# A change to a kernel

A Trainium2 kernel in Tile. Each change is traced through the code before it is run; then its result is given, and at the end why.

## The inputs

From the reference program:

~~~python
kernel_name = 'mk_cond_resid_d2_seqx_r2_08221c'
_drawn_inputs = setup_inputs
def setup_inputs(seed: int=0):
    np.random.seed(seed)
    _w = jnp.asarray
    def _rec_inputs():
        import jax
        import jax.numpy as jnp
        _rk = jax.random.key(seed)
        x = -0.0003929 + 0.9999 * jax.random.normal(jax.random.fold_in(_rk, 1), (4, 1024, 1024), jnp.float32)
        _lenS = 1024 - jax.random.randint(jax.random.fold_in(_rk, 7), (4,), 0, max(1, 1024 // 4) + 1, jnp.int32)
        _lenS2 = 1024 - jax.random.randint(jax.random.fold_in(_rk, 8), (4,), 0, max(1, 1024 // 4) + 1, jnp.int32)
        cond_2048 = 0.00782532 + 1.00527 * jax.random.normal(jax.random.fold_in(_rk, 11), (4, 1024), jnp.float32)
        return (x, cond_2048)
    x, cond_2048 = _rec_inputs()
    def _L0_cond_setup():
        import jax, jax.numpy as jnp
        import numpy as np
        HEADS = 16
        EPS = 1e-06
        def _rms_norm(x, g):
            xf = x.astype(jnp.float32)
            y = xf * jax.lax.rsqrt(jnp.mean(xf * xf, axis=-1, keepdims=True) + EPS)
            return y.astype(x.dtype) * g
        key = jax.random.key(seed)
        ks = jax.random.split(key, 6)
        b, n, dim, emb_dim = (4, 1024, 1024, 1024)
        d_head = dim // HEADS
        return {'x': jax.random.normal(ks[0], (b, n, dim), jnp.float32), 'emb': jax.random.normal(ks[1], (b, 1, emb_dim), jnp.float32), 'W_emb': jax.random.normal(ks[2], (emb_dim, 2 * dim), jnp.float32) * emb_dim ** (-0.5), 'b_emb': jnp.zeros((2 * dim,), jnp.float32), 'g_norm': jnp.ones((dim,), jnp.float32), 'W_qkv': jax.random.normal(ks[3], (dim, 3 * dim), jnp.float32) * dim ** (-0.5), 'g_q': jnp.ones((d_head,), jnp.float32), 'g_k': jnp.ones((d_head,), jnp.float32), 'W_out': jax.random.normal(ks[4], (dim, dim), jnp.float32) * dim ** (-0.5)}
    _L0_cond_all = _L0_cond_setup()
    _L0_cond_in = {k: v for k, v in _L0_cond_all.items() if k in ('W_emb', 'b_emb', 'g_norm', 'W_qkv', 'g_q', 'g_k', 'W_out')}
    del _L0_cond_all
    def _L1_cond_setup():
        import jax, jax.numpy as jnp
        import numpy as np
        key = jax.random.key(seed)
        k1, k2, k3 = jax.random.split(key, 3)
        B, L, D, K = (4, 2048, 1024, 4)
        x = jax.random.normal(k1, (B, L, D), dtype=jnp.float32)
        w = jax.random.normal(k2, (K, 1, D), dtype=jnp.float32) * 0.1
        b = jax.random.normal(k3, (D,), dtype=jnp.float32) * 0.1
        return {'x': x, 'w': w, 'b': b}
    _L1_cond_all = _L1_cond_setup()
    _L1_cond_in = {k: v for k, v in _L1_cond_all.items() if k in ('b',)}
    del _L1_cond_all
    return {'x': x, 'cond_2048': cond_2048, 'L0_cond_W_emb': _L0_cond_in['W_emb'], 'L0_cond_b_emb': _L0_cond_in['b_emb'], 'L0_cond_g_norm': _L0_cond_in['g_norm'], 'L0_cond_W_qkv': _L0_cond_in['W_qkv'], 'L0_cond_g_q': _L0_cond_in['g_q'], 'L0_cond_g_k': _L0_cond_in['g_k'], 'L0_cond_W_out': _L0_cond_in['W_out'], 'L1_cond_b': _L1_cond_in['b']}
def setup_inputs(seed=0):
    import zlib
    import numpy as np
    out = dict(_drawn_inputs(seed))
    spreads = {'L0_cond_b_emb': (0.0, 0.1),
     'L0_cond_g_norm': (1.0, 0.578),
     'L0_cond_g_q': (1.0, 0.6),
     'L0_cond_g_k': (1.0, 0.6)}
    factors = {}
    for name, (base, spread) in spreads.items():
        noise = np.random.default_rng([zlib.crc32(name.encode()), seed]).standard_normal(out[name].shape)
        drawn = base * np.exp(spread * noise) if base else spread * noise
        out[name] = jnp.asarray(drawn.astype(out[name].dtype))
    for name, factor in factors.items():
        out[name] = (out[name] * factor).astype(out[name].dtype)
    return out
~~~

## The kernel

This version passes the check below. Lines that stand in the diff are not repeated here, as marked.

~~~python
import math
from contextlib import ExitStack
import concourse.bass as bass
import concourse.tile as tile
from concourse import mybir
from concourse.masks import make_identity
from concourse._compat import with_exitstack
F32 = mybir.dt.float32
AF = mybir.ActivationFunctionType
ALU = mybir.AluOpType
AX = mybir.AxisListType
P = 128
HEADS = 16
EPS = 1e-06
@with_exitstack
def kernel_body(
    ctx: ExitStack,
    tc: tile.TileContext,
    x: bass.AP,
    cond: bass.AP,
    w_emb: bass.AP,
    b_emb: bass.AP,
    g_norm: bass.AP,
    w_qkv: bass.AP,
    g_q: bass.AP,
    g_k: bass.AP,
    w_out: bass.AP,
    conv_b: bass.AP,
    out: bass.AP,
):
    nc = tc.nc
    B, N, DIM = x.shape
    D = DIM // HEADS
    NJ = DIM // P
    NT = N // P
    HN = N // 2
# ... lines 37 to 52 stand in the diff
        turn[0] ^= 1
        if turn[0]:
            nc.scalar.copy(dst, src)
        else:
# ... lines 57 to 66 stand in the diff
    rows = const.tile([NR, P], F32, name="rows")
    nc.sync.dma_start(rows[R_COND:R_G, :], cond.rearrange("k (j p) -> (k j) p", p=P))
    nc.sync.dma_start(rows[R_G:R_CB, :], g_norm.rearrange("(j p) -> j p", p=P))
    nc.sync.dma_start(rows[R_CB:R_BE, :], conv_b.rearrange("(j p) -> j p", p=P))
    nc.sync.dma_start(rows[R_BE:R_GQ, :], b_emb.rearrange("(j p) -> j p", p=P))
    for i, g in enumerate((g_q, g_k)):
        for h in range(2):
            nc.sync.dma_start(rows[R_GQ + i : R_GQ + i + 1, h * D : (h + 1) * D], g.rearrange("(o d) -> o d", o=1))
    cols_ps = ps_t.tile([P, 512], F32, tag="t", name="cols_ps")
    nc.tensor.transpose(cols_ps[:, :NR], rows, ident[:NR, :NR])
    cols = const.tile([P, NR], F32, name="cols")
    nc.vector.tensor_copy(cols, cols_ps[:, :NR])
# ... lines 79 to 91 stand in the diff
                mod_ps[:, c, :], we[:, k, :], condT[:, k, :], start=(k == 0), stop=(k == NJ - 1)
            )
    mod = const.tile([P, 2 * NJ, B], F32, name="mod")
    nc.vector.tensor_add(
        mod, mod_ps, cols[:, R_BE:R_GQ].unsqueeze(2).to_broadcast([P, 2 * NJ, B])
    )
    gain = const.tile([P, NJ, B], F32, name="gain")
    nc.vector.scalar_tensor_tensor(
        gain,
        mod[:, :NJ, :],
        1.0,
        cols[:, R_G:R_CB].unsqueeze(2).to_broadcast([P, NJ, B]),
        ALU.add,
        ALU.mult,
    )
# ... lines 107 to 416 stand in the diff
    "L0_cond_W_emb",
    "L0_cond_b_emb",
    "L0_cond_g_norm",
    "L0_cond_W_qkv",
    "L0_cond_g_q",
    "L0_cond_g_k",
    "L0_cond_W_out",
    "L1_cond_b",
]
_OUTS = [((4, 1024, 1024), "float32")]
def kernel(**inputs):
    import numpy as _np
    import concourse.bacc as _bacc
    import concourse.tile as _tile
    from concourse import mybir as _mybir
    from concourse.bass_utils import run_bass_kernel_spmd as _run
    nc = _bacc.Bacc("TRN2", target_bir_lowering=False, num_devices=1)
    arrays, args = {}, []
    for name in _INS:
        a = _np.ascontiguousarray(inputs[name])
        arrays[f"in_{name}_dram"] = a
        args.append(nc.dram_tensor(f"in_{name}_dram", a.shape, _mybir.dt.from_np(a.dtype), kind="ExternalInput").ap())
    for i, (shape, dtype) in enumerate(_OUTS):
        dt = _mybir.dt.from_np(_np.dtype(dtype))
        args.append(nc.dram_tensor(f"out_{i}_dram", shape, dt, kind="ExternalOutput").ap())
    with _tile.TileContext(nc) as tc:
        kernel_body(tc, *args)
    r = _run(nc, [arrays], core_ids=[0])
    return r.results[0]["out_0_dram"]
~~~

## The check

Each version is built for the chip and then run in the instruction-level simulator with its race detector on. The run must end, and the outputs must be finite and agree with the reference within bounds. A version can fail by a data race, a semaphore race, a deadlock, NaN or inf, wrong values, a read of memory that it has not written, or a refusal by the build. The simulator fills memory that was never written with NaN and refuses most reads of bytes that still belong to an earlier tile. Tile gives a tile its slot at its first write; tiles of one tag take their slots in the order in which the code first writes them, while other ready work may be reordered; a deadlock over slots is found when the kernel is built.

## Change 1, to the kernel above

~~~diff
--- before.py
+++ after.py
@@ -37,16 +37,17 @@
     HT = NT // 2
     TAPS = cond.shape[0]
     PAD = TAPS - 1
-    QG = 2
-    NQG = NT // QG
+    W3 = 3 * P
+    KH = NJ // 2
     assert 2 * D == P and HN == 512 and B == TAPS
     const = ctx.enter_context(tc.tile_pool(name="const", bufs=1))
     wpool = ctx.enter_context(tc.tile_pool(name="wpool", bufs=1))
     apool = ctx.enter_context(tc.tile_pool(name="apool", bufs=1))
-    small = ctx.enter_context(tc.tile_pool(name="small", bufs=4))
+    small = ctx.enter_context(tc.tile_pool(name="small", bufs=2))
     ps_s = ctx.enter_context(tc.tile_pool(name="ps_s", bufs=2, space=bass.MemoryType.PSUM))
-    ps_t = ctx.enter_context(tc.tile_pool(name="ps_t", bufs=2, space=bass.MemoryType.PSUM))
     ps_m = ctx.enter_context(tc.tile_pool(name="ps_m", bufs=2, space=bass.MemoryType.PSUM))
+    ps_a = ctx.enter_context(tc.tile_pool(name="ps_a", bufs=1, space=bass.MemoryType.PSUM))
+    ps_t = ctx.enter_context(tc.tile_pool(name="ps_t", bufs=1, space=bass.MemoryType.PSUM))
     ctx.enter_context(tc.manual_schedule(engines={mybir.EngineType.PE}))
     turn = [0]
     def evacuate(dst, src):
@@ -57,10 +58,8 @@
             nc.vector.tensor_copy(dst, src)
     ident = const.tile([P, P], F32, name="ident")
     make_identity(nc, ident)
-    headmean = const.tile([P, 2], F32, name="headmean")
-    nc.vector.memset(headmean, 0.0)
-    nc.vector.memset(headmean[0:D, 0:1], 1.0 / D)
-    nc.vector.memset(headmean[D:P, 1:2], 1.0 / D)
+    ones = const.tile([P, D], F32, name="ones")
+    nc.vector.memset(ones, 1.0)
     R_COND, R_G, R_CB, R_BE = 0, TAPS * NJ, (TAPS + 1) * NJ, (TAPS + 2) * NJ
     R_GQ = R_BE + 2 * NJ
     NR = R_GQ + 2
@@ -79,13 +78,21 @@
     condT = const.tile([P, NJ, B], F32, name="condT")
     nc.vector.tensor_copy(condT, cols[:, R_COND:R_G].rearrange("p (b j) -> p j b", j=NJ))
     gqk = const.tile([P, 1], F32, name="gqk")
-    nc.vector.tensor_mul(gqk, cols[:, R_GQ : R_GQ + 1], cols[:, R_GQ + 1 : R_GQ + 2])
+    nc.vector.scalar_tensor_tensor(
+        gqk,
+        cols[:, R_GQ : R_GQ + 1],
+        1.0 / math.sqrt(D),
+        cols[:, R_GQ + 1 : R_GQ + 2],
+        ALU.mult,
+        ALU.mult,
+    )
     tap_self = const.tile([P, NJ], F32, name="tap_self")
     nc.vector.tensor_scalar_add(tap_self, cols[:, R_COND + PAD * NJ : R_G], 1.0)
+    halo = const.tile([P, NJ, PAD], F32, name="halo")
     mod_ps = ps_m.tile([P, 512], F32, tag="m", name="mod_ps")
     mod_ps = mod_ps[:, : 2 * NJ * B].rearrange("p (c b) -> p c b", b=B)
     for c in range(2 * NJ):
-        we = wpool.tile([P, NJ, P], F32, tag="w", name=f"we_{c}", bufs=4)
+        we = apool.tile([P, NJ, P], F32, tag="sp", name=f"we_{c}", bufs=10)
         nc.sync.dma_start(we, w_emb[:, c * P : (c + 1) * P].rearrange("(k p) d -> p k d", p=P))
         for k in range(NJ):
             nc.tensor.matmul(
@@ -107,310 +114,347 @@
     def rsqrt_(t):
         nc.scalar.activation(t, t, AF.Sqrt)
         nc.vector.reciprocal(t, t)
-    def norm_units(b, half, xnT):
-        xts = []
-        rn = small.tile([P, HT], F32, tag="rn", name=f"rn_{b}_{half}", bufs=2)
-        def load():
-            ss = small.tile([P, HT, 2], F32, tag="ss", name=f"ss_{b}_{half}", bufs=2)
-            for i in range(HT):
-                t0 = (half * HT + i) * P
-                xt = apool.tile([P, DIM], F32, tag="x", name=f"xt_{b}_{half}_{i}", bufs=5)
-                nc.sync.dma_start(xt, x[b, t0 : t0 + P, :])
+    class Quarter:
+        def __init__(self, b, q, xnT):
+            self.b, self.q, self.xnT = b, q, xnT
+        def load(self):
+            b, q = self.b, self.q
+            ss = small.tile([P, 2, 2], F32, tag="ss", name=f"ss_{b}_{q}")
+            rn = small.tile([P, 2], F32, tag="rn", name=f"rn_{b}_{q}")
+            self.xt = {}
+            for i in range(2):
+                t0 = (2 * q + i) * P
                 for g in range(2):
-                    sq = apool.tile([P, HN], F32, tag="sq", name=f"xsq_{b}_{half}_{i}_{g}", bufs=2)
-                    nc.scalar.activation(
-                        sq, xt[:, g * HN : (g + 1) * HN], AF.Square, accum_out=ss[:, i, g : g + 1]
-                    )
-                xts.append(xt)
+                    xt = apool.tile([P, HN], F32, tag="x", name=f"xt_{b}_{q}_{i}_{g}", bufs=9)
+                    nc.sync.dma_start(xt, x[b, t0 : t0 + P, g * HN : (g + 1) * HN])
+                    sq = apool.tile([P, HN], F32, tag="x", name=f"xsq_{b}_{q}_{i}_{g}", bufs=9)
+                    nc.scalar.activation(sq, xt, AF.Square, accum_out=ss[:, i, g : g + 1])
+                    self.xt[i, g] = xt
             nc.vector.tensor_add(rn, ss[:, :, 0], ss[:, :, 1])
             nc.vector.tensor_scalar(rn, rn, 1.0 / DIM, EPS, ALU.mult, ALU.add)
             rsqrt_(rn)
-            for i in range(HT):
-                nc.vector.tensor_scalar_mul(xts[i], xts[i], rn[:, i : i + 1])
-        def chunks(js):
-            for j in js:
-                tp = ps_t.tile([P, 512], F32, tag="t", name=f"xtp_{b}_{half}_{j}")
+            for i in range(2):
+                for g in range(2):
+                    nc.vector.tensor_scalar_mul(self.xt[i, g], self.xt[i, g], rn[:, i : i + 1])
+        def chunks(self, g):
+            b, q = self.b, self.q
+            tp = ps_s.tile([P, 4, 2 * P], F32, tag="s", name=f"xtp_{b}_{q}_{g}")
+            for jj in range(4):
+                for i in range(2):
+                    nc.tensor.transpose(
+                        tp[:, jj, i * P : (i + 1) * P], self.xt[i, g][:, jj * P : (jj + 1) * P], ident
+                    )
+            for jj in range(4):
+                j = 4 * g + jj
+                dst = self.xnT[:, j, q * 2 * P : (q + 1) * 2 * P]
+                s, t = gain[:, j, b : b + 1], mod[:, NJ + j, b : b + 1]
+                if jj // 2:
+                    nc.scalar.activation(dst, tp[:, jj, :], AF.Identity, bias=t, scale=s)
+                else:
+                    nc.vector.tensor_scalar(dst, tp[:, jj, :], s, t, ALU.mult, ALU.add)
+    class Pair:
+        def __init__(self, b, c):
+            self.b, self.c = b, c
+            self.qk = {}
+        def load(self):
+            b, c = self.b, self.c
+            self.w = []
+            for kh in range(2):
+                w = wpool.tile([P, KH, W3], F32, tag="w", name=f"w_{b}_{c}_{kh}", bufs=3)
+                for s in range(3):
+                    col = s * DIM + c * P
+                    nc.sync.dma_start(
+                        w[:, :, s * P : (s + 1) * P],
+                        w_qkv[kh * HN : (kh + 1) * HN, col : col + P].rearrange("(k p) d -> p k d", p=P),
+                    )
+                self.w.append(w)
+        def begin(self):
+            b, c = self.b, self.c
+            self.v = apool.tile([P, NT, P], F32, tag="v", name=f"v_{b}_{c}", bufs=3)
+            self.qT = apool.tile([P, N], F32, tag="qT", name=f"qT_{b}_{c}", bufs=2)
+            self.kT = apool.tile([P, N], F32, tag="kT", name=f"kT_{b}_{c}", bufs=2)
+        def project(self, t):
+            b, c = self.b, self.c
+            pm = ps_m.tile([P, 512], F32, tag="m", name=f"pqkv_{b}_{c}_{t}")
+            for k in range(NJ):
+                nc.tensor.matmul(
+                    pm[:, :W3],
+                    xn[b][:, k, t * P : (t + 1) * P],
+                    self.w[k // KH][:, k % KH, :],
+                    start=(k == 0),
+                    stop=(k == NJ - 1),
+                )
+            g = t // HT
+            if t % HT == 0:
+                self.qk[g] = apool.tile([P, HT, 2 * P], F32, tag="qk", name=f"qk_{b}_{c}_{g}", bufs=2)
+            nc.scalar.copy(self.qk[g][:, t % HT, :], pm[:, : 2 * P])
+            nc.vector.tensor_copy(self.v[:, t, :], pm[:, 2 * P : W3])
+            if t % HT == HT - 1:
+                self.normalize(g)
+        def normalize(self, g):
+            b, c = self.b, self.c
+            qk = self.qk[g].rearrange("p t (h d) -> p (t h) d", d=D)
+            ms = small.tile([P, 4 * HT], F32, tag="ms", name=f"ms_{b}_{c}_{g}")
+            for i in range(2):
+                sq = apool.tile([P, 2 * HT, D], F32, tag="x", name=f"sq_{b}_{c}_{g}_{i}", bufs=9)
+                part = qk[:, 2 * HT * i : 2 * HT * (i + 1), :]
+                nc.gpsimd.tensor_tensor(sq, part, part, ALU.mult)
+                nc.vector.tensor_reduce(ms[:, 2 * HT * i : 2 * HT * (i + 1)], sq, AX.X, ALU.add)
+            nc.vector.tensor_scalar(ms, ms, 1.0 / D, EPS, ALU.mult, ALU.add)
+            rsqrt_(ms)
+            nc.vector.tensor_mul(qk, qk, ms.unsqueeze(2).to_broadcast([P, 4 * HT, D]))
+        def transposes(self, g):
+            b, c = self.b, self.c
+            cols_ = slice(g * HN, (g + 1) * HN)
+            for s, dst in ((1, self.kT), (0, self.qT)):
+                tp = ps_t.tile([P, 512], F32, tag="t", name=f"qkt_{b}_{c}_{g}_{s}")
                 for i in range(HT):
                     nc.tensor.transpose(
-                        tp[:, i * P : (i + 1) * P], xts[i][:, j * P : (j + 1) * P], ident
+                        tp[:, i * P : (i + 1) * P], self.qk[g][:, i, s * P : (s + 1) * P], ident
                     )
-                dst = xnT[:, j, half * HN : (half + 1) * HN]
-                s, t = gain[:, j, b : b + 1], mod[:, NJ + j, b : b + 1]
-                if j % 2:
-                    nc.scalar.activation(dst, tp, AF.Identity, bias=t, scale=s)
+                if s:
+                    nc.vector.tensor_scalar_mul(dst[:, cols_], tp, gqk)
                 else:
-                    nc.vector.tensor_scalar(dst, tp, s, t, ALU.mult, ALU.add)
-        return [load, lambda: chunks(range(NJ // 2)), lambda: chunks(range(NJ // 2, NJ))]
-    class Pair:
-        pass
-    def qk_units(b, c, xnT, pr):
-        pr.ms = small.tile([P, 2, NT, 2], F32, tag="ms", name=f"ms_{b}_{c}", bufs=2)
-        pr.qscale = small.tile([P, NT, 2], F32, tag="qscale", name=f"qscale_{b}_{c}", bufs=2)
-        pr.t = [
-            apool.tile([P, N], F32, tag=tag, name=f"{tag}_{b}_{c}", bufs=2) for tag in ("qT", "kT")
-        ]
-        ws = []
-        def load():
-            for s in range(2):
-                w = wpool.tile([P, NJ, P], F32, tag="w", name=f"w_{b}_{c}_{s}", bufs=4)
-                col = s * DIM + c * P
-                nc.sync.dma_start(w, w_qkv[:, col : col + P].rearrange("(k p) d -> p k d", p=P))
-                ws.append(w)
-        def project(s, half):
-            cols_ = slice(half * HN, (half + 1) * HN)
-            pm = ps_m.tile([P, 512], F32, tag="m", name=f"pqk_{b}_{c}_{s}_{half}")
-            for k in range(NJ):
+                    nc.scalar.copy(dst[:, cols_], tp)
+    class Unit:
+        def __init__(self, pr, half):
+            self.pr, self.half = pr, half
+            self.name = f"{pr.b}_{pr.c}_{half}"
+            self.sp = []
+        def scores(self, kts):
+            pr = self.pr
+            for kt in kts:
+                ps = ps_s.tile([P, 2, HN], F32, tag="s", name=f"s_{self.name}_{kt}")
+                for h in range(2):
+                    nc.tensor.matmul(
+                        ps[:, h, :],
+                        pr.kT[h * D : (h + 1) * D, kt * P : (kt + 1) * P],
+                        pr.qT[h * D : (h + 1) * D, self.half * HN : (self.half + 1) * HN],
+                        start=True,
+                        stop=True,
+                    )
+                sp = apool.tile([P, 2, HN], F32, tag="sp", name=f"sp_{self.name}_{kt}", bufs=10)
+                nc.scalar.copy(sp, ps)
+                self.sp.append(sp)
+                if kt == 1:
+                    self.mx = apool.tile([P, 2, HN], F32, tag="mx", name=f"mx_{self.name}", bufs=1)
+                if kt:
+                    nc.vector.tensor_max(self.mx, self.mx if kt > 1 else self.sp[0], sp)
+        def maximum(self):
+            tp = ps_s.tile([P, 2 * HT, P], F32, tag="s", name=f"mxt_{self.name}")
+            mx = self.mx.rearrange("p h (t q) -> p (h t) q", q=P)
+            for i in range(2 * HT):
+                nc.tensor.transpose(tp[:, i, :], mx[:, i, :], ident)
+            self.m = small.tile([P, 2 * HT], F32, tag="m", name=f"m_{self.name}")
+            nc.vector.tensor_reduce(self.m, tp, AX.X, ALU.max)
+        def softmax(self):
+            mb = ps_s.tile([P, 2 * HT, P], F32, tag="s", name=f"mb_{self.name}")
+            for i in range(2 * HT):
+                nc.tensor.transpose(mb[:, i, :], self.m[:, i : i + 1].to_broadcast([P, P]), ident)
+            mb = mb.rearrange("p (h t) q -> p h (t q)", h=2)
+            self.sum = apool.tile([P, 2, HN], F32, tag="sum", name=f"sum_{self.name}", bufs=1)
+            for kt in range(NT):
+                sp = self.sp[kt]
+                nc.vector.tensor_sub(sp, sp, mb)
+                nc.scalar.activation(sp, sp, AF.Exp)
+                if kt:
+                    nc.gpsimd.tensor_tensor(self.sum, self.sum if kt > 1 else self.sp[0], sp, ALU.add)
+        def values(self, kts):
+            if kts[0] == 0:
+                self.pav = ps_a.tile([P, HN], F32, tag="a", name=f"pav_{self.name}")
+            for kt in kts:
+                for h in range(2):
+                    nc.tensor.matmul(
+                        self.pav[h * D : (h + 1) * D, :],
+                        self.pr.v[:, kt, h * D : (h + 1) * D],
+                        self.sp[kt][:, h, :],
+                        start=(kt == 0),
+                        stop=(kt == NT - 1),
+                    )
+        def finish(self):
+            b, c = self.pr.b, self.pr.c
+            tot = ps_t.tile([P, HN], F32, tag="t", name=f"tot_{self.name}")
+            for h in range(2):
                 nc.tensor.matmul(
-                    pm, ws[s][:, k, :], xnT[:, k, cols_], start=(k == 0), stop=(k == NJ - 1)
-                )
-            sq = apool.tile([P, HN], F32, tag="sq", name=f"sq_{b}_{c}_{s}_{half}", bufs=2)
-            nc.scalar.activation(sq, pm, AF.Square)
-            if s == 0:
-                nc.vector.tensor_copy(pr.t[0][:, cols_], pm)
-            else:
-                nc.vector.tensor_scalar_mul(pr.t[1][:, cols_], pm, gqk)
-            mt = ps_t.tile([P, 512], F32, tag="t", name=f"mt_{b}_{c}_{s}_{half}")
+                    tot[h * D : (h + 1) * D, :], ones, self.sum[:, h, :], start=True, stop=True
+                )
+            rec = apool.tile([P, HN], F32, tag="rec", name=f"rec_{self.name}", bufs=1)
+            nc.vector.reciprocal(rec, tot)
+            if self.half == 0:
+                oTs[b, c] = apool.tile([P, N], F32, tag="oT", name=f"oT_{b}_{c}", bufs=9)
+            nc.vector.tensor_mul(oTs[b, c][:, self.half * HN : (self.half + 1) * HN], self.pav, rec)
+    class Out:
+        def __init__(self, b, j, half):
+            self.b, self.j, self.half = b, j, half
+            self.name = f"{b}_{j}_{half}"
+        def load(self):
+            b, j, half = self.b, self.j, self.half
+            js = slice(j * P, (j + 1) * P)
+            self.w = []
+            for kh in range(2):
+                w = wpool.tile([P, KH, P], F32, tag="wo", name=f"wo_{self.name}_{kh}", bufs=3)
+                nc.sync.dma_start(w, w_out[kh * HN : (kh + 1) * HN, js].rearrange("(k p) d -> p k d", p=P))
+                self.w.append(w)
+            d = self.w[j // KH][:, j % KH, :]
+            nc.vector.tensor_add(d, d, ident)
+            self.xc = apool.tile([P, HT, P], F32, tag="x", name=f"xc_{self.name}", bufs=9)
+            nc.sync.dma_start(
+                self.xc, x[b, half * HN : (half + 1) * HN, js].rearrange("(t p) d -> p t d", p=P)
+            )
+        def product(self, kh):
+            b, j, half = self.b, self.j, self.half
+            if kh == 0:
+                self.pm = ps_m.tile([P, 512], F32, tag="m", name=f"po_{self.name}")
+            for k in range(kh * KH, (kh + 1) * KH):
+                nc.tensor.matmul(
+                    self.pm,
+                    self.w[kh][:, k % KH, :],
+                    oTs[b, k][:, half * HN : (half + 1) * HN],
+                    start=(k == 0),
+                    stop=False,
+                )
+            if kh == 0:
+                return
             for i in range(HT):
                 nc.tensor.matmul(
-                    mt[:, 2 * i : 2 * i + 2], sq[:, i * P : (i + 1) * P], headmean, start=True, stop=True
-                )
-            nc.vector.tensor_scalar_add(
-                pr.ms[:, s, half * HT : (half + 1) * HT, :].rearrange("p t h -> p (t h)"),
-                mt[:, : 2 * HT],
-                EPS,
-            )
-        def finish():
-            rsqrt_(pr.ms.rearrange("p s t h -> p (s t h)"))
-            nc.vector.tensor_scalar_mul(pr.qscale, pr.ms[:, 0], 1.0 / math.sqrt(D))
-            for half in range(2):
-                cols_ = slice(half * HN, (half + 1) * HN)
-                rb = apool.tile([P, HT, 2, D], F32, tag="rb", name=f"rbk_{b}_{c}_{half}", bufs=2)
-                nc.vector.tensor_copy(
-                    rb,
-                    pr.ms[:, 1, half * HT : (half + 1) * HT, :].unsqueeze(3).to_broadcast([P, HT, 2, D]),
-                )
-                tp = ps_t.tile([P, 512], F32, tag="t", name=f"rkt_{b}_{c}_{half}")
-                for i in range(HT):
-                    nc.tensor.transpose(
-                        tp[:, i * P : (i + 1) * P], rb[:, i].rearrange("p h d -> p (h d)"), ident
-                    )
-                nc.vector.tensor_mul(pr.t[1][:, cols_], pr.t[1][:, cols_], tp)
-        return load, [lambda s=s, h=h: project(s, h) for s in range(2) for h in range(2)], finish
-    def v_units(b, g, xnT, v):
-        ws = []
-        def load():
-            w = wpool.tile([P, NJ, 2 * P], F32, tag="wv", name=f"wv_{b}_{g}", bufs=1)
-            col = 2 * DIM + g * 2 * P
-            nc.sync.dma_start(w, w_qkv[:, col : col + 2 * P].rearrange("(k p) d -> p k d", p=P))
-            ws.append(w)
-        def project(u):
-            pm = ps_m.tile([P, 512], F32, tag="m", name=f"pv_{b}_{g}_{u}")
-            for i in range(2):
-                t0 = (2 * u + i) * P
-                for k in range(NJ):
-                    nc.tensor.matmul(
-                        pm[:, i * 2 * P : (i + 1) * 2 * P],
-                        xnT[:, k, t0 : t0 + P],
-                        ws[0][:, k, :],
-                        start=(k == 0),
-                        stop=(k == NJ - 1),
-                    )
-            evacuate(v[:, 2 * u : 2 * u + 2, :].rearrange("p t d -> p (t d)"), pm)
-        return load, [lambda u=u: project(u) for u in range(NT // 2)]
-    def softmax_tile(pr, st, b, c, qt):
-        sps = [
-            ps_s.tile([P, N], F32, tag="s", name=f"s_{b}_{c}_{qt}_{h}") for h in range(2)
-        ]
-        for half in range(2):
-            for h in range(2):
-                nc.tensor.matmul(
-                    sps[h][:, half * HN : (half + 1) * HN],
-                    pr.t[0][h * D : (h + 1) * D, qt * P : (qt + 1) * P],
-                    pr.t[1][h * D : (h + 1) * D, half * HN : (half + 1) * HN],
-                    start=True,
-                    stop=True,
-                )
-        for h in range(2):
-            sc = pr.qscale[:, qt, h : h + 1]
-            nm = small.tile([P, 1], F32, tag="nm", name=f"nm_{b}_{c}_{qt}_{h}")
-            nc.vector.tensor_reduce(nm, sps[h], AX.X, ALU.max, negate=True)
-            nc.vector.tensor_mul(nm, nm, sc)
-            pt = apool.tile([P, N], F32, tag="p", name=f"p_{b}_{c}_{qt}_{h}", bufs=8)
-            i = qt % QG
-            nc.scalar.activation(
-                pt, sps[h], AF.Exp, bias=nm, scale=sc, accum_out=st.rs[:, i, h : h + 1]
-            )
-            st.p[(i, h)] = pt
-    def attend_begin(st):
-        st.pav = ps_m.tile([P, 512], F32, tag="m", name=f"pav_{st.name}")
-    def transpose_keys(st, kts):
-        for kt in kts:
-            tp = ps_t.tile([P, 512], F32, tag="t", name=f"ptp_{st.name}_{kt}")
-            for h in range(2):
-                for i in range(QG):
-                    o = (h * QG + i) * P
-                    nc.tensor.transpose(
-                        tp[:, o : o + P], st.p[(i, h)][:, kt * P : (kt + 1) * P], ident
-                    )
-            pT = apool.tile([P, 2, QG * P], F32, tag="pT", name=f"pT_{st.name}_{kt}", bufs=7)
-            evacuate(pT.rearrange("p h q -> p (h q)"), tp)
-            st.pT[kt] = pT
-    def attend_keys(st, kts):
-        for kt in kts:
-            for h in range(2):
-                nc.tensor.matmul(
-                    st.pav[h * D : (h + 1) * D, : QG * P],
-                    st.v[:, kt, st.vcol + h * D : st.vcol + (h + 1) * D],
-                    st.pT[kt][:, h, :],
-                    start=(kt == 0),
-                    stop=(kt == NT - 1),
-                )
-    def attend_end(st):
-        nc.vector.reciprocal(st.rs, st.rs)
-        rb = small.tile([P, QG, 2, D], F32, tag="rbo", name=f"rbo_{st.name}", bufs=2)
-        nc.vector.tensor_copy(rb, st.rs.unsqueeze(3).to_broadcast([P, QG, 2, D]))
-        tp = ps_t.tile([P, 512], F32, tag="t", name=f"rot_{st.name}")
-        for i in range(QG):
-            nc.tensor.transpose(
-                tp[:, i * P : (i + 1) * P], rb[:, i].rearrange("p h d -> p (h d)"), ident
-            )
-        nc.scalar.copy(st.o, st.pav[:, : QG * P])
-        nc.vector.tensor_mul(st.o, st.o, tp[:, : QG * P])
-    def out_unit(b, j, oT):
-        js = slice(j * P, (j + 1) * P)
-        w = wpool.tile([P, NJ, P], F32, tag="w", name=f"wo_{b}_{j}", bufs=4)
-        nc.sync.dma_start(w, w_out[:, js].rearrange("(k p) d -> p k d", p=P))
-        nc.vector.tensor_add(w[:, j, :], w[:, j, :], ident)
-        xc = apool.tile([P, NT, P], F32, tag="x", name=f"xc_{b}_{j}", bufs=5)
-        nc.sync.dma_start(xc, x[b, :, js].rearrange("(t p) d -> p t d", p=P))
-        x1 = apool.tile([P, PAD + N], F32, tag="x1", name=f"x1_{b}_{j}", bufs=1)
-        nc.vector.memset(x1[:, :PAD], 0.0)
-        y = apool.tile([P, N], F32, tag="x", name=f"y_{b}_{j}", bufs=5)
-        for half in range(2):
-            pm = ps_m.tile([P, 512], F32, tag="m", name=f"po_{b}_{j}_{half}")
-            for k in range(NJ):
-                nc.tensor.matmul(
-                    pm, w[:, k, :], oT[k][:, half * HN : (half + 1) * HN], start=(k == 0), stop=False
-                )
-            for i in range(HT):
-                nc.tensor.matmul(
-                    pm[:, i * P : (i + 1) * P],
-                    xc[:, half * HT + i, :],
+                    self.pm[:, i * P : (i + 1) * P],
+                    self.xc[:, i, :],
                     ident,
                     start=False,
                     stop=(i == HT - 1),
                 )
-            nc.scalar.copy(x1[:, PAD + half * HN : PAD + (half + 1) * HN], pm)
+            x1 = apool.tile([P, PAD + HN], F32, tag="x1", name=f"x1_{self.name}", bufs=2)
+            if half:
+                nc.vector.tensor_copy(x1[:, :PAD], halo[:, j, :])
+            else:
+                nc.vector.memset(x1[:, :PAD], 0.0)
+            nc.scalar.copy(x1[:, PAD:], self.pm)
+            self.y = apool.tile([P, HN], F32, tag="x", name=f"y_{self.name}", bufs=9)
             nc.scalar.activation(
-                y[:, half * HN : (half + 1) * HN],
-                pm,
+                self.y,
+                self.pm,
                 AF.Identity,
                 bias=cols[:, R_CB + j : R_CB + j + 1],
                 scale=tap_self[:, j : j + 1],
             )
-        for k in range(PAD - 1, -1, -1):
-            r = R_COND + k * NJ + j
-            nc.vector.scalar_tensor_tensor(
-                y, x1[:, k : k + N], cols[:, r : r + 1], y, ALU.mult, ALU.add
+            for k in range(PAD - 1, -1, -1):
+                r = R_COND + k * NJ + j
+                nc.vector.scalar_tensor_tensor(
+                    self.y, x1[:, k : k + HN], cols[:, r : r + 1], self.y, ALU.mult, ALU.add
+                )
+            if half == 0:
+                nc.vector.tensor_copy(halo[:, j, :], x1[:, HN : HN + PAD])
+        def store(self):
+            b, j, half = self.b, self.j, self.half
+            tp = ps_t.tile([P, 512], F32, tag="t", name=f"otp_{self.name}")
+            for i in range(HT):
+                nc.tensor.transpose(
+                    tp[:, i * P : (i + 1) * P], self.y[:, i * P : (i + 1) * P], ident
+                )
+            ot = apool.tile([P, HT, P], F32, tag="x", name=f"ot_{self.name}", bufs=9)
+            evacuate(ot.rearrange("p t d -> p (t d)"), tp)
+            nc.gpsimd.dma_start(
+                out[b, half * HN : (half + 1) * HN, j * P : (j + 1) * P].rearrange("(t p) d -> p t d", p=P), ot
             )
-        ot = apool.tile([P, NT, P], F32, tag="x", name=f"ot_{b}_{j}", bufs=5)
+    SEGMENTS = 6
+    xn, oTs, pairs, quarters = {}, {}, {}, {}
+    def outs(b, half, js):
+        pieces, late = [], None
+        for j in js:
+            o = Out(b, j, half)
+            pieces.append((0.0, o.load))
+            pieces.append((3.5, lambda o=o: o.product(0)))
+            if late is not None:
+                pieces.append((0.4, late))
+            pieces.append((3.9, lambda o=o: o.product(1)))
+            late = o.store
+        pieces.append((0.4, late))
+        return pieces
+    def start_batch(b):
+        xn[b] = apool.tile([P, NJ, N], F32, tag="xnT", name=f"xnT_{b}", bufs=1)
+        for q in range(4):
+            quarters[b, q] = Quarter(b, q, xn[b])
+    order = [(b, c) for b in range(B) for c in range(NJ)]
+    def between(n, half):
+        b, c = order[n]
+        pieces = []
+        if half == 0:
+            pieces.append((0.0, lambda: pairs[b, c].transposes(1)))
+        nxt = order[n + 1] if n + 1 < len(order) else None
+        if nxt is not None:
+            if half == 0:
+                pr = pairs[nxt] = Pair(*nxt)
+                pieces.append((0.0, pr.load))
+                if nxt[1] == 0:
+                    start_batch(nxt[0])
+            pr = pairs[nxt]
+            if nxt[1] == 0:
+                for q in (2 * half, 2 * half + 1):
+                    pieces.append((0.0, quarters[nxt[0], q].load))
+                    for g in range(2):
+                        pieces.append((0.9, lambda q=q, g=g: quarters[nxt[0], q].chunks(g)))
+            if half == 0:
+                pieces.append((0.0, pr.begin))
+            else:
+                pieces.append((0.9, lambda: pr.transposes(0)))
+            pieces += [(5.2, lambda t=t: pr.project(t)) for t in range(half * HT, (half + 1) * HT)]
+        if b > 0 and 2 * c + half < 3:
+            js = [(0, 0, 5), (0, 5, 8, 1, 0, 2), (1, 2, 8)][2 * c + half]
+            for i in range(0, len(js), 3):
+                pieces += outs(b - 1, js[i], range(js[i + 1], js[i + 2]))
+        if nxt is None and half == 1:
+            pieces += outs(b, 0, range(NJ))
+        return pieces
+    def cut(pieces, empty):
+        total, parts = sum(t for t, _ in pieces), SEGMENTS - empty
+        stretches, done = [[] for _ in range(SEGMENTS)], 0.0
+        for t, piece in pieces:
+            part = min(parts - 1, int(parts * (done + t / 2) / max(total, 1e-9)))
+            stretches[empty + part].append(piece)
+            done += t
+        return stretches
+    start_batch(0)
+    first = pairs[order[0]] = Pair(*order[0])
+    first.load()
+    first.begin()
+    for q in range(4):
+        quarters[0, q].load()
+        for g in range(2):
+            quarters[0, q].chunks(g)
+        for t in (2 * q, 2 * q + 1):
+            first.project(t)
+    first.transposes(0)
+    last = None
+    for n in range(len(order)):
         for half in range(2):
-            tp = ps_t.tile([P, 512], F32, tag="t", name=f"otp_{b}_{j}_{half}")
-            for i in range(HT):
-                t0 = (half * HT + i) * P
-                nc.tensor.transpose(tp[:, i * P : (i + 1) * P], y[:, t0 : t0 + P], ident)
-            evacuate(ot[:, half * HT : (half + 1) * HT, :].rearrange("p t d -> p (t d)"), tp)
-        nc.gpsimd.dma_start(out[b, :, js].rearrange("(t p) d -> p t d", p=P), ot)
-    xn = {}
-    vs = {}
-    oTs = {}
-    pairs = {}
-    def pair_units(b, c):
-        units = []
-        if c == 0:
-            def begin(b=b):
-                xn[b] = apool.tile([P, NJ, N], F32, tag="xnT", name=f"xnT_{b}", bufs=1)
-            units.append(begin)
-            lazy = []
-            def norm(half, n, b=b):
-                if n == 0:
-                    lazy.append(norm_units(b, half, xn[b]))
-                lazy[half][n]()
-            units += [lambda h=h, n=n: norm(h, n) for h in range(2) for n in range(3)]
-        made = {}
-        def loads():
-            pr = pairs[b, c] = Pair()
-            made["qk"] = qk_units(b, c, xn[b], pr)
-            made["qk"][0]()
-            if c % 2 == 0:
-                v = vs[b, c // 2] = apool.tile(
-                    [P, NT, 2 * P], F32, tag="v", name=f"v_{b}_{c // 2}", bufs=2
-                )
-                made["v"] = v_units(b, c // 2, xn[b], v)
-                made["v"][0]()
-        units.append(loads)
-        units += [lambda i=i: made["qk"][1][i]() for i in range(4)]
-        units.append(lambda: made["qk"][2]())
-        if c % 2 == 0:
-            units += [lambda i=i: made["v"][1][i]() for i in range(NT // 2)]
-        return units
-    class Step:
-        pass
-    order = [(b, c) for b in range(B) for c in range(NJ)]
-    for unit in pair_units(*order[0]):
-        unit()
-    ready = []
-    todo = []
-    def product():
-        if not ready:
-            return
-        st, kts = ready.pop(0)
-        if kts[0] == 0:
-            attend_begin(st)
-        attend_keys(st, kts)
-        if kts[-1] == NT - 1:
-            attend_end(st)
-    def transposes():
-        if todo:
-            st, kts = todo.pop(0)
-            transpose_keys(st, kts)
-            ready.append((st, kts))
-    def keys(st):
-        return [(st, range(i * NT // QG, (i + 1) * NT // QG)) for i in range(QG)]
-    last = None
-    for n, (b, c) in enumerate(order):
-        between = []
-        if n + 1 < len(order):
-            between += pair_units(*order[n + 1])
-        if c == 0 and b > 0:
-            between += [lambda j=j, b=b: out_unit(b - 1, j, oTs[b - 1]) for j in range(NJ)]
-        if c == 0:
-            oTs[b] = []
-        oTs[b].append(apool.tile([P, N], F32, tag="oT", name=f"oT_{b}_{c}", bufs=9))
-        for qg in range(NQG):
-            st = Step()
-            st.name = f"{b}_{c}_{qg}"
-            st.p = {}
-            st.pT = {}
-            st.v, st.vcol = vs[b, c // 2], (c % 2) * P
-            st.o = oTs[b][c][:, qg * QG * P : (qg + 1) * QG * P]
-            st.rs = small.tile([P, QG, 2], F32, tag="rs", name=f"rs_{st.name}")
+            unit = Unit(pairs[order[n]], half)
+            ends = n == len(order) - 1 and half == 1
+            stretches = iter(cut(between(n, half), 2 if ends else 0))
+            def fill():
+                for piece in next(stretches):
+                    piece()
+            unit.scores((0, 1))
             if last is not None:
-                todo += keys(last)
-            last = st
-            for i in range(QG):
-                softmax_tile(pairs[b, c], st, b, c, qg * QG + i)
-                product()
-                slot, slots = qg * QG + i, NQG * QG
-                for unit in between[slot * len(between) // slots : (slot + 1) * len(between) // slots]:
-                    unit()
-                transposes()
-    todo += keys(last)
-    while todo or ready:
-        transposes()
-        product()
-    for j in range(NJ):
-        out_unit(B - 1, j, oTs[B - 1])
+                last.values(range(0, HT))
+            fill()
+            unit.scores((2, 3))
+            fill()
+            unit.scores((4, 5))
+            if last is not None:
+                last.values(range(HT, NT))
+                last.finish()
+            fill()
+            unit.scores((6, 7))
+            fill()
+            unit.maximum()
+            fill()
+            unit.softmax()
+            fill()
+            last = unit
+    last.values(range(NT))
+    last.finish()
+    for _, piece in outs(B - 1, 1, range(NJ)):
+        piece()
 _INS = [
     "x",
     "cond_2048",
~~~

### Trace

1. Hunks in order.
- Hunk 1: `W3 = 384`, `KH = 4`; `small` drops to 2 bufs; PSUM pools become `ps_s` 2, `ps_m` 2, `ps_a` 1, `ps_t` 1.
- Hunk 2: `headmean` goes, `ones` [128, 64] comes.
- Hunk 3: `gqk` takes in 1/sqrt(D); `halo` [128, 8, 3] is new; `we` moves to tag "sp", 10 bufs.
- Hunk 4: the body is replaced. `Quarter` normalises 256 tokens, `Pair` projects q, k and v together, `Unit` does transposed scores and softmax over 512 queries, `Out` does one half of one output column block. `between`/`cut` interleave them, with PE in code order.

2. PSUM. "s" holds [P, 4, 256], [P, 2, 512] or [P, 8, 128], all 4 KiB, so 2 slots take 4 banks. "m" takes 2, "a" 1, "t" 1: 8 of 8. Fits exactly.

3. SBUF in bytes.
- apool: sp 40960, x 9*2048 = 18432, v 12288, qT 8192, kT 8192, qk 8192, mx 4096, sum 4096, rec 2048, oT 36864, x1 4120, xnT 32768; together 180248.
- wpool: w 3*6144 = 18432 and wo 3*2048 = 6144.
- const is 2188, small 240.
- Total 207252. The Trainium skill (SBUF page) gives about 208 KiB usable, 212992. Rounding const, small and x1 up to 128 bytes gives 208640, still inside. The removed version summed to about 211000, so space shrinks.

4. Names and constants. `NR = 66` still holds, and `R_GQ` and `R_GQ+1` are g_q and g_k. `qscale` carried 1/sqrt(D); now only `gqk` does, and only kT is multiplied by it (`if s:` with s = 1 for k). The scale is applied once.

5. Projection layout. `w[:, :, s*P:(s+1)*P]` holds q, k, v; `pm[:, :256]` goes to qk and `pm[:, 256:384]` to v. `normalize` views 4 tiles as 16 groups of 64, squares in two parts of 8 groups, reduces into ms[0:8] and ms[8:16], then applies 1/D, EPS, root and reciprocal. All 16 columns are written before `rsqrt_`. The GpSimd operands are SBUF, as that engine requires.

6. Are kT columns read before they are written? Unit half 0 reads `kT[:, kt*P:...]` for kt up to 7; `transposes(0)` gives columns 0 to 511 only. `transposes(1)` is the first piece of half 0 with weight 0.0, so `part = 0` and it runs in the first `fill()`, before `scores((4, 5))`. For the last pair that list totals 0, and `max(total, 1e-9)` still gives part 0. The next pair's `transposes(0)` comes in half 1 after projects 0 to 3 of half 0. Closed by that order.

7. Softmax algebra. Scores are [keys, head, query]. `mx` starts at kt = 1 from `self.sp[0]` and sp[1], and takes 2 to 7 in turn. Eight transposes give [query, key], the reduction gives m[query, i], and the transposed broadcast gives m along all partitions. i is `(h t)` both ways, so `mb` lines up with sp. `sum` also starts at kt = 1 with sp[0] + sp[1]. `ones` summed over 128 key partitions gives the denominator on all 64 rows of each head. The largest exponent is 0, so no overflow and no zero denominator.

8. Is the stride-0 operand `self.m[:, i:i+1].to_broadcast([P, P])` legal for TensorE? The old code copied broadcasts out first. The partition dimension still steps one row, and the later step of 0 is an element step; the skill's TensorE page even includes 0 in its range for fast weight load. Nothing printed refuses it, but it is a residual uncertainty.

9. PSUM row and column tiles. The two heads' scores use rows 0–63 and 64–127. The PSUM page warns against two row tiles in one bank; `ps[:, 0, :]` and `ps[:, 1, :]` are 2 KiB each, so they lie in different banks. `pav` and `tot` have heads in one bank but on quadrants 0–1 and 2–3, with K = 128, so each start clears only its own quadrants. `pav` stays open across other work, but "a" has one bank used for nothing else.

10. "sp" slots. Units hold 8. At `scores((0, 1))`: 8 + 2 = 10. `last.values(range(0, HT))` frees 4; `scores` 2 to 5 bring 4 + 6 = 10. `values(range(HT, NT))` frees the rest before scores 6 and 7. Does any PE wait point forward? The freeing matmuls precede the needing scores in PE order. Setup: 16 `we` tiles pass through 10 slots, freed by their own matmuls. No cycle.

11. "x", 9 slots. `Quarter.load` writes xt, xsq alternately, eight in all; xsq dies at once and four xt live to the chunks. In `outs`, y of j, xc of j+1 and ot of j overlap: three. Those lists come after the quarters and projects, never interleaved. Live count stays below 9.

12. Other tags. xnT has one slot: the last read of xn[b] is the projection of (b, 7), done in period (b, 6) half 1; batch b+1 first writes in period (b, 7). v with 3: n-1 is read by `last.values`, n by the unit, n+1 is being written. qk with 2: the current g1 leaves at `transposes(1)` before the next pair needs more. qT and kT with 2: only n and n+1 are live. w with 3: pair n's tiles are finished in the period before n+1 loads. sum, mx, rec and "t" each finish before the next writer in code order.

13. oT, 9 slots. Batch b-1 has 8, (b, 0) is the ninth. (b, 1) is first written in `last.finish()` of period (b, 1) half 1; all outs of b-1 end in period (b, 1) half 0, since 2c+half is 0, 1, 2. Coverage is half 0: 0–5, 5–8; half 1: 0–2, 2–8. Complete.

14. Are outs ever ahead of their oT? Half 1 starts in period (b, 0) half 1, after (b-1, 7, 1) finished in half 0. The last batch's half 0 runs in period (3, 7) half 1 with `empty = 2`, so its first piece falls in the third fill, after `last.finish()`. There are six `fill()` calls for six stretches. Half 1 follows the final finish. Closed.

15. Convolution. x1 is 3 + 512; half 0 zeroes its head and saves `x1[:, 512:515]`, tokens 509–511, into halo[:, j]; half 1 of the same j reads it before the next batch overwrites it. `tap_self` and the bias act as before. The identity added to `self.w[j // KH][:, j % KH, :]` lands on row block j. `product` covers k 0–3 and 4–7, start only at 0, then the four transposing accumulations of xc.

16. Vector reads of PSUM: `tensor_sub(sp, sp, mb)`, `reciprocal(rec, tot)` and the product of `pav` with rec each take one PSUM tensor. Two-bank reads are allowed. Bank-sharing readers, such as qk by ScalarE and v by VectorE from one `pm`, are serialised by Tile.

17. Weighing: no fault found. The riskiest new access is the reuse of "sp" at exactly 10 of 10; `last.values(range(0, HT))` before `scores((2, 3))` closes it. Remaining doubt is builder acceptance of the broadcast transpose. The forecast is a pass.

Verdict before the run: it passes the check (chance of passing: 84 in 100).

### Result

The version passed the check.

## Why change 1 passed

A near version read memory that it had not written, or went out of bounds:

~~~text
RuntimeError: Attempt to read data for sbuf tensor kT_3_7_14356 (id: 1643) accessed memory that's potentially conflicting with
  - kT_3_5_13600 (line 175, id: 1567)
~~~

From that version to this one:

~~~diff
--- before.py
+++ after.py
@@ -380,5 +380,5 @@
         pieces = []
         if half == 0:
-            pieces.append((0.9, lambda: pairs[b, c].transposes(1)))
+            pieces.append((0.0, lambda: pairs[b, c].transposes(1)))
         nxt = order[n + 1] if n + 1 < len(order) else None
         if nxt is not None:
~~~

The easiest place to break is the order between `transposes(1)`, which writes columns 512–1023 of `kT`, and `scores((4, 5))` and `scores((6, 7))`, which read them. Only the list position chosen by `cut` sets that order; Tile cannot order a read after a write that the code issues later.

With weight 0.0 the piece gives `int(6 * 0 / max(total, 1e-9))` = 0, so it runs in the first `fill()`, after `scores((0, 1))`.

With weight 0.9, earlier pairs still gave part 0, because four projections of 5.2 bring the total to at least 21.7. In the half-0 period of pair (3, 7), `nxt` is None and no `outs` are added, so the piece is alone: `int(6 * 0.45 / 0.9)` = 3, the fourth `fill()`, after `scores((6, 7))`. Scores 4 to 7 then read unwritten columns.

The message fits: `kT_3_7` conflicts with `kT_3_5`, the earlier tile in the same slot, since `bufs=2` alternates pairs. `transposes(0)` had written only the first half of the new tile. The deciding rule, that a read must not meet bytes still belonging to an earlier tile, comes from the message; the ordering comes from the code.

The trace in hindsight. Step 6 decided it: it asked whether columns 512–1023 are written before key tiles 4 to 7 are scored, and worked the last pair separately, where "that list totals 0, and `max(total, 1e-9)` still gives part 0". The near version broke exactly there. Step 17 named "sp" at 10 of 10 as riskiest, whereas the near version failed on `kT`. The pass settles the doubt of step 8 for the builder and simulator: the broadcast `self.m` operand was accepted. Its behaviour on a chip was not run.

To carry over. When pieces of work are placed by relative weights, recompute the placement for the last iteration, where the list may hold a single piece, and check that each producer still lands before the reads that need it.
